# Expert slots: seven-product block multiplication for the second expert matmul and for one slot's first, and accumulating scatters into the output

A Trainium2 kernel in Tile, reviewed for correctness before it was run.

## The reference

~~~python
import numpy as np
import jax
import jax.numpy as jnp
def _softmax(x, axis=-1):
    return jax.nn.softmax(x, axis=axis)
def _gelu(x):
    return jax.nn.gelu(x, approximate=True)
def _silu(x):
    return jax.nn.silu(x)
def _sigmoid(x):
    return jax.nn.sigmoid(x)
def _layernorm(x, axis=-1, eps=1e-05):
    m = jnp.mean(x, axis=axis, keepdims=True)
    v = jnp.var(x, axis=axis, keepdims=True)
    return (x - m) / jnp.sqrt(v + eps)
def _scatter_add(tgt, idx, src, axis=0):
    return tgt.at[idx].add(src)
def _segment_sum(src, seg, n):
    return jax.ops.segment_sum(src, seg, n)
kernel_name = 'mk_flamingo_gated_d1_seqx_r4_717db2'
def setup_inputs(seed: int=0):
    np.random.seed(seed)
    _w = jnp.asarray
    def _rec_inputs():
        import jax
        import jax.numpy as jnp
        _rk = jax.random.key(seed)
        x = -0.0002928 + 1 * jax.random.normal(jax.random.fold_in(_rk, 1), (4, 1024, 256), jnp.float32)
        _lenS = 1024 - jax.random.randint(jax.random.fold_in(_rk, 7), (4,), 0, max(1, 1024 // 4) + 1, jnp.int32)
        _lenS2 = 64 - jax.random.randint(jax.random.fold_in(_rk, 8), (4,), 0, max(1, 64 // 4) + 1, jnp.int32)
        _ctx_1024P = jax.random.normal(jax.random.fold_in(_rk, 11), (4, 16, 256), jnp.float32)
        _ctx_1024c = jax.random.dirichlet(jax.random.fold_in(_rk, 511), 0.3 * jnp.ones((16,), jnp.float32), (4, 64))
        _ctx_1024t = jnp.einsum('bsk,bkd->bsd', _ctx_1024c, _ctx_1024P)
        _ctx_1024t = _ctx_1024t * jax.lax.rsqrt(jnp.mean(jnp.square(_ctx_1024t)) + 1e-12) * 0.953939
        ctx_1024 = -1.39393e-06 + 0.999914 * (_ctx_1024t + 0.3 * jax.random.normal(jax.random.fold_in(_rk, 611), (4, 64, 256), jnp.float32))
        _g = jax.random.normal(jax.random.fold_in(_rk, 9001), (2, 1), jnp.float32)
        _g = jnp.sign(_g) * jnp.maximum(jnp.abs(_g), 1.0) + (_g == 0) * 1.0
        g_xattn = _g[0]
        g_ffn = _g[1]
        return (x, ctx_1024, g_xattn, g_ffn)
    x, ctx_1024, g_xattn, g_ffn = _rec_inputs()
    def _L0_xattn_setup():
        import jax, jax.numpy as jnp
        import numpy as np
        B, L, D_MODEL = (2, 512, 256)
        N_HEADS, D_K = (16, 64)
        key = jax.random.key(seed)
        ks = jax.random.split(key, 8)
        std = float(np.sqrt(2.0 / (D_MODEL + D_K)))
        std_p = float(np.sqrt(1.0 / (N_HEADS * D_K)))
        return {'q': jax.random.normal(ks[0], (B, L, D_MODEL), jnp.float32), 'k': jax.random.normal(ks[1], (B, L, D_MODEL), jnp.float32), 'v': jax.random.normal(ks[2], (B, L, D_MODEL), jnp.float32), 'w_qs': jax.random.normal(ks[3], (N_HEADS, D_MODEL, D_K), jnp.float32) * std, 'w_ks': jax.random.normal(ks[4], (N_HEADS, D_MODEL, D_K), jnp.float32) * std, 'w_vs': jax.random.normal(ks[5], (N_HEADS, D_MODEL, D_K), jnp.float32) * std, 'w_proj': jax.random.normal(ks[6], (D_MODEL, N_HEADS * D_K), jnp.float32) * std_p, 'b_proj': jnp.zeros((D_MODEL,), jnp.float32)}
    _L0_xattn_all = _L0_xattn_setup()
    _L0_xattn_in = {k: v for k, v in _L0_xattn_all.items() if k in ('w_qs', 'w_ks', 'w_vs', 'w_proj', 'b_proj')}
    del _L0_xattn_all
    def _L0_ffn_setup():
        import jax, jax.numpy as jnp
        import numpy as np
        K = 2
        key = jax.random.key(seed)
        k1, k2, k3, k4 = jax.random.split(key, 4)
        B, S, D, E, F = (2, 256, 256, 8, 1024)
        x = jax.random.normal(k1, (B, S, D), dtype=jnp.float32)
        gate_w = jax.random.normal(k2, (E, D), dtype=jnp.float32) * (1.0 / np.sqrt(D))
        w1 = jax.random.normal(k3, (E, D, F), dtype=jnp.float32) * (1.0 / np.sqrt(D))
        w2 = jax.random.normal(k4, (E, F, D), dtype=jnp.float32) * (1.0 / np.sqrt(F))
        return {'x': x, 'gate_w': gate_w, 'w1': w1, 'w2': w2}
    _L0_ffn_all = _L0_ffn_setup()
    _L0_ffn_in = {k: v for k, v in _L0_ffn_all.items() if k in ('gate_w', 'w1', 'w2')}
    del _L0_ffn_all
    return {'x': x, 'ctx_1024': ctx_1024, 'g_xattn': g_xattn, 'g_ffn': g_ffn, 'L0_xattn_w_qs': _L0_xattn_in['w_qs'], 'L0_xattn_w_ks': _L0_xattn_in['w_ks'], 'L0_xattn_w_vs': _L0_xattn_in['w_vs'], 'L0_xattn_w_proj': _L0_xattn_in['w_proj'], 'L0_xattn_b_proj': _L0_xattn_in['b_proj'], 'L0_ffn_gate_w': _L0_ffn_in['gate_w'], 'L0_ffn_w1': _L0_ffn_in['w1'], 'L0_ffn_w2': _L0_ffn_in['w2']}
def reference(x, ctx_1024, g_xattn, g_ffn, L0_xattn_w_qs, L0_xattn_w_ks, L0_xattn_w_vs, L0_xattn_w_proj, L0_xattn_b_proj, L0_ffn_gate_w, L0_ffn_w1, L0_ffn_w2):
    import jax
    import jax.numpy as jnp
    def _L0_xattn_ref(q, k, v, w_qs, w_ks, w_vs, w_proj, b_proj):
        import jax, jax.numpy as jnp
        import numpy as np
        B, L, D_MODEL = (2, 512, 256)
        N_HEADS, D_K = (16, 64)
        qh = jnp.einsum('bld,hdk->hblk', q, w_qs)
        kh = jnp.einsum('bld,hdk->hblk', k, w_ks)
        vh = jnp.einsum('bld,hdk->hblk', v, w_vs)
        attn = jax.nn.softmax(jnp.einsum('hblk,hbmk->hblm', qh, kh), axis=-1)
        out = jnp.einsum('hblm,hbmk->hblk', attn, vh) * qh
        out = out.transpose(1, 2, 0, 3).reshape(q.shape[0], q.shape[1], -1)
        return out @ w_proj.T + b_proj
    def _L0_ffn_ref(x, gate_w, w1, w2):
        import jax, jax.numpy as jnp
        import numpy as np
        K = 2
        D = x.shape[-1]
        xt = x.reshape(-1, D)
        T = xt.shape[0]
        E = gate_w.shape[0]
        logits = jnp.einsum('td,ed->te', xt, gate_w)
        w_topk, sel = jax.lax.top_k(logits, K)
        w_topk = jax.nn.softmax(w_topk.astype(jnp.float32), axis=-1).astype(x.dtype)
        combine = jnp.zeros((T, E), dtype=x.dtype)
        combine = combine.at[jnp.arange(T)[:, None], sel].add(w_topk)
        h = jax.nn.silu(jnp.einsum('td,edf->tef', xt, w1))
        y = jnp.einsum('tef,efd->ted', h, w2)
        out = jnp.einsum('ted,te->td', y, combine)
        return out.reshape(x.shape)
    x = x + jnp.tanh(g_xattn[0]) * _L0_xattn_ref(_layernorm(x, axis=-1), ctx_1024, ctx_1024, L0_xattn_w_qs, L0_xattn_w_ks, L0_xattn_w_vs, L0_xattn_w_proj, L0_xattn_b_proj)
    x = x + jnp.tanh(g_ffn[0]) * _L0_ffn_ref(_layernorm(x, axis=-1), L0_ffn_gate_w, L0_ffn_w1, L0_ffn_w2)
    return x
_drawn_inputs = setup_inputs
def setup_inputs(seed=0):
    import zlib
    import numpy as np
    out = dict(_drawn_inputs(seed))
    spreads = {'L0_xattn_b_proj': (0.0, 0.1)}
    factors = {}
    for name, (base, spread) in spreads.items():
        noise = np.random.default_rng([zlib.crc32(name.encode()), seed]).standard_normal(out[name].shape)
        drawn = base * np.exp(spread * noise) if base else spread * noise
        out[name] = jnp.asarray(drawn.astype(out[name].dtype))
    for name, factor in factors.items():
        out[name] = (out[name] * factor).astype(out[name].dtype)
    return out
~~~

## The kernel before

This version passed the check below.

Parts that the change does not touch are left out, as marked.

~~~python
from contextlib import ExitStack, nullcontext
import concourse.bass as bass
import concourse.tile as tile
from concourse import mybir
from concourse._compat import with_exitstack
from concourse.masks import make_identity
F32 = mybir.dt.float32
I32 = mybir.dt.int32
AF = mybir.ActivationFunctionType
ALU = mybir.AluOpType
AX = mybir.AxisListType
PSUM = bass.MemoryType.PSUM
P = 128
EPS = 1e-5
NOWHERE = 1 << 20
@with_exitstack
def kernel_body(
    ctx: ExitStack,
    tc: tile.TileContext,
    x: bass.AP,
    context: bass.AP,
    g_xattn: bass.AP,
# ... lines 23 to 32 left out
):
    nc = tc.nc
    B, L, D = x.shape
    M = context.shape[1]
    H, _, DK = w_qs.shape
    E, _, F = w1.shape
    assert (D, M, DK, H % 2, F % P) == (256, 64, 64, 0, 0)
    T = 4
    G = T * P
    NG = B * L // G
    GB = L // G
    NP = H // 2
    NC = D // P
    NF = F // P
    N = B * L
    S = 2 * P
    NS = (2 * N + E * (S - 1)) // S
    SPARE = NS - 2 * N // S
    HG = NG // 2
    NA = -(-(2 * HG * G - E * (S - 1)) // S)
    NB = NS - NA
    NW = 8
    OFTEN, RARELY = 21, 23
    BEHIND = 12 * S
    Q = 32
    RW = D + 8
    const = ctx.enter_context(tc.tile_pool(name="const", bufs=1))
    blocks = ctx.enter_context(tc.tile_pool(name="blocks", bufs=1))
    shares = {"group": 8, "weight": 7, "hidden": 2}
    soft = ctx.enter_context(tc.tile_pool(name="soft", bufs=2))
    npool = ctx.enter_context(tc.tile_pool(name="n", bufs=3))
    rows = ctx.enter_context(tc.tile_pool(name="rows", bufs=2))
    work = ctx.enter_context(tc.tile_pool(name="work", bufs=3))
    routed = ctx.enter_context(tc.tile_pool(name="routed", bufs=6))
    small = ctx.enter_context(tc.tile_pool(name="small", bufs=3))
    ps2 = ctx.enter_context(tc.tile_pool(name="ps2", bufs=2, space=PSUM))
    ps1 = ctx.enter_context(tc.tile_pool(name="ps1", bufs=4, space=PSUM))
    def block(shape, name, share):
        return blocks.tile(shape, F32, tag=share, bufs=shares[share], name=name)
    def bank(name, spare=False):
        if spare:
            return ps2.tile([P, 2, 512], F32, tag="ps2", name=name)[:, 0]
        return ps1.tile([P, 512], F32, tag="ps1", name=name)
    xf = x.rearrange("b l d -> (b l) d").rearrange("(g t p) d -> g p t d", p=P, t=T)
    of = out.rearrange("b l d -> (b l) d").rearrange("(g t p) d -> g p t d", p=P, t=T)
    ctx_sb = soft.tile([P, NC, D], F32, tag="pr", name="ctx_sb")
# ... lines 79 to 81 left out
    dram = ctx.enter_context(tc.tile_pool(name="dram", bufs=1, space=bass.MemoryType.DRAM))
    table_rows = E * N + BEHIND
    table = dram.tile([table_rows, RW], F32, tag="table", name="table")
    outf = out.rearrange("b l d -> (b l) d")
    kept = [const.tile([P, T * RW], F32, tag=f"x{g}", name=f"x{g}") for g in range(NG)]
# ... lines 87 to 90 left out
    def later(load):
        for first in first_loads:
            tc.add_manual_dep(
# ... lines 94 to 98 left out
        return load
    def load_heads(w, name, queues, share, heads_of):
        t = block([P, NC, H, DK], name, share)
        def load(heads):
# ... lines 103 to 126 left out
    bias = const.tile([P, D], F32, tag="bias", name="bias")
    nc.sync.dma_start(bias, b_proj.partition_broadcast(P))
    tg = const.tile([P, 2], F32, tag="tg", name="tg")
    nc.sync.dma_start(tg[:, 0:1], g_xattn.partition_broadcast(P))
    nc.sync.dma_start(tg[:, 1:2], g_ffn.partition_broadcast(P))
    W = P // T
    gw = const.tile([P, NC, W], F32, tag="gw", name="gw")
# ... lines 134 to 142 left out
    ident = const.tile([P, P], F32, tag="ident", name="ident")
# ... lines 144 to 146 left out
    eps = const.tile([P, 1], F32, tag="eps", name="eps")
    nc.vector.memset(eps, EPS)
    before = const.tile([P, E, E], F32, tag="before", name="before")
# ... lines 150 to 152 left out
    earlier = const.tile([P, P], F32, tag="earlier", name="earlier")
# ... lines 154 to 157 left out
    ones = const.tile([P, P], F32, tag="ones", name="ones")
    nc.gpsimd.memset(ones, 1.0)
    start_row = const.tile([P, E], F32, tag="start_row", name="start_row")
    nc.gpsimd.iota(start_row, pattern=[[N, E]], base=0, channel_multiplier=0, allow_small_or_imprecise_dtypes=True)
    token = const.tile([P, N // P], I32, tag="token", name="token")
    nc.gpsimd.iota(token, pattern=[[P, N // P]], base=0, channel_multiplier=1)
    edge = const.tile([1, N // P], F32, tag="edge", name="edge")
    nc.gpsimd.iota(edge, pattern=[[P, N // P]], base=0, channel_multiplier=0, allow_small_or_imprecise_dtypes=True)
    slot_no = const.tile([1, NB], F32, tag="slot_no", name="slot_no")
    nc.gpsimd.iota(slot_no, pattern=[[1, NB]], base=0, channel_multiplier=0, allow_small_or_imprecise_dtypes=True)
    next_expert = const.tile([1, 2 * E], F32, tag="next_expert", name="next_expert")
    nc.vector.memset(next_expert, 1.0)
    nc.vector.memset(next_expert[:, E - 1 : E], 1.0 - E)
    taken = const.tile([P, E], F32, tag="taken", name="taken")
# ... lines 172 to 177 left out
    empty = const.tile([P, RW], F32, tag="empty", name="empty")
# ... lines 179 to 182 left out
    def apart(tensor, dma, part=None, behind=()):
# ... lines 184 to 186 left out
        for writer in writers:
            tc.add_manual_dep(
# ... lines 189 to 205 left out
    def ln_stats(groups, name):
        n = len(groups) * T
        mv = small.tile([P, n, 2], F32, tag="mv", name=f"mv_{name}")
        for i in range(n):
            st = small.tile([P, 6], F32, tag="st", name=f"st_{name}_{i}")
# ... lines 211 to 214 left out
        rstd = small.tile([P, n, 1], F32, tag="rstd", name=f"rstd_{name}")
# ... lines 216 to 218 left out
    def ln_norm(g, stats, name):
        mv, rstd = stats[g]
        nT[g] = npool.tile([P, NC, G], F32, tag="nT", name=f"nT_{name}_{g}")
# ... lines 222 to 225 left out
        elif first:
            keep = npool.tile([P, T, D], F32, tag="nT", name=f"keep_{name}_{g}")
        pt = [bank(f"pt_{name}_{g}_{c}", first) for c in range(NC)]
        for t in range(T):
            xn = keep[:, t, :] if keep is not None else work.tile([P, D], F32, tag="xn", name=f"xn_{name}_{g}_{t}")
# ... lines 231 to 245 left out
    def transposed_context():
# ... lines 247 to 254 left out
        ctxT = npool.tile([P, NC, B * M], F32, tag="nT", name="ctxT")
# ... lines 256 to 280 left out
    def values(ctxT):
        n = 512 // P
        for b0 in range(0, B, 2):
            for p0 in range(0, NP, n):
# ... lines 285 to 302 left out
                yield
    def halves(name, share="group"):
        return [block([P, NP // 2, G], f"{name}_{i}", share) for i in range(2)]
    def of_pair(t, p):
# ... lines 307 to 320 left out
    def probabilities(g, t, qT):
        sc = ps2.tile([P, NP // 2, 2, 2, M], F32, tag="ps2", name=f"sc_{g}_{t}")
# ... lines 323 to 331 left out
        mx = small.tile([P, H], F32, tag="mx", name=f"mx_{g}_{t}")
        nc.vector.tensor_reduce(mx, scv, AX.X, ALU.max)
        pr = soft.tile([P, H, M], F32, tag="pr", name=f"pr_{g}_{t}")
# ... lines 335 to 338 left out
        sm = small.tile([P, H], F32, tag="sm", name=f"sm_{g}_{t}")
# ... lines 340 to 344 left out
        return pr
    def transpose_probabilities(g, t, pr, aT):
        prv = pr.rearrange("p (i j) m -> p i (j m)", j=2)
        n = 512 // P
# ... lines 349 to 355 left out
    def attend(g, pairs, qT, aT):
        for q in range(pairs[0] // 2, pairs[-1] // 2 + 1):
            po = [bank(f"po_{g}_{2 * q + j}") for j in range(2)]
            for r in range(2):
                for j in range(2):
                    half = slice(j * M, (j + 1) * M)
                    i = q * 2 + r
                    nc.tensor.matmul(
# ... lines 364 to 366 left out
                        start=True,
                        stop=True,
                    )
            for j in range(2):
                own = of_pair(qT, 2 * q + j)
                nc.vector.tensor_tensor(own, po[j], own, ALU.mult)
    def project(g, qT, t0):
        pp = bank(f"pp_{g}_{t0}").rearrange("p (t d) -> p t d", d=D)
        for i in range(2):
            t = t0 + i
            for p in range(NP):
                nc.tensor.matmul(
                    pp[:, i, :],
                    of_pair(qT, p)[:, t * P : (t + 1) * P],
# ... lines 381 to 387 left out
    R = GB * T
    def scores_of(shape, name):
        return small.tile([P] + shape, F32, tag=name.split("_")[0], bufs=1, name=name)
    def logits(g, lg):
        pl = bank(f"pl_{g}")[:, :P]
        for c in range(NC):
            for t in range(T):
                nc.tensor.matmul(
                    pl[t * W : (t + 1) * W],
                    gw[:, c, :],
                    nT[g][:, c, t * P : (t + 1) * P],
                    start=(c == 0),
                    stop=(c == NC - 1),
                )
        lT = work.tile([P, D], F32, tag="xn", name=f"lT_{g}")[:, :P]
        nc.vector.tensor_copy(lT, pl)
        pt = bank(f"pl_t_{g}")[:, :P]
        nc.tensor.transpose(pt, lT, ident)
        first = g % GB * T
        nc.vector.tensor_copy(
            lg[:, first : first + T], pt.rearrange("p (t w) -> p t w", w=W)[:, :, :E]
        )
    def route(lg, name):
        cmp = soft.tile([P, 2, R, E, E], F32, tag="pr", name=f"cmp_{name}")
        ahead, same = cmp[:, 0], cmp[:, 1]
        shape = [P, R, E, E]
        other = lg.unsqueeze(2).to_broadcast(shape)
        own = lg.unsqueeze(3).to_broadcast(shape)
        nc.vector.tensor_tensor(ahead, other, own, ALU.is_gt)
        nc.vector.tensor_tensor(same, other, own, ALU.is_equal)
        nc.vector.tensor_tensor(same, same, before.unsqueeze(1).to_broadcast(shape), ALU.mult)
        nc.vector.tensor_tensor(ahead, ahead, same, ALU.add)
        rank = scores_of([R, E], f"rank_{name}")
        nc.vector.tensor_reduce(rank, ahead, AX.X, ALU.add)
        chosen = scores_of([R, E], f"chosen_{name}")
        nc.vector.tensor_scalar(chosen, rank, 2.0, None, ALU.is_lt)
        prior = scores_of([R, E], f"prior_{name}")
        for i in range(R):
# ... lines 426 to 428 left out
        nc.vector.tensor_reduce(top, lg, AX.X, ALU.max)
        nc.vector.tensor_tensor(lg, lg, top.unsqueeze(2).to_broadcast([P, R, E]), ALU.subtract)
        nc.scalar.activation(lg, lg, AF.Exp)
        nc.vector.tensor_tensor(lg, lg, chosen, ALU.mult)
        tot = scores_of([R], f"tot_{name}")
        nc.vector.tensor_reduce(tot, lg, AX.X, ALU.add)
        nc.vector.reciprocal(tot, tot)
        nc.vector.tensor_scalar(tot, tot, tg[:, 1:2], None, ALU.mult)
        weight = scores_of([R, E], f"weight_{name}")
        nc.vector.tensor_tensor(
            weight, lg, tot.unsqueeze(2).to_broadcast([P, R, E]), ALU.mult
        )
        return rank, weight, chosen, prior
    def place(groups, routing, name):
        rank, weight, chosen, prior = routing
        pr = bank(f"prow_{name}")[:, : R * E]
        nc.tensor.matmul(pr, earlier, chosen.rearrange("p t e -> p (t e)"), start=True, stop=False)
        nc.tensor.matmul(pr, ones, prior.rearrange("p t e -> p (t e)"), start=False, stop=True)
        row = scores_of([R, E], f"row_{name}")
        nc.vector.tensor_tensor(
            row,
            pr.rearrange("p (t e) -> p t e", e=E),
            start_row.unsqueeze(1).to_broadcast([P, R, E]),
            ALU.add,
        )
        of_choice = soft.tile([P, 2, 2, R, E], F32, tag="pr", name=f"of_choice_{name}")
        for k in range(2):
            nc.vector.scalar_tensor_tensor(of_choice[:, k, 0], rank, float(k), row, ALU.is_equal, ALU.mult)
            nc.vector.scalar_tensor_tensor(of_choice[:, k, 1], rank, float(k), weight, ALU.is_equal, ALU.mult)
        found = small.tile([P, 2, 2, R], F32, tag="found", bufs=1, name=f"found_{name}")
        nc.vector.tensor_reduce(found, of_choice, AX.X, ALU.add)
        to_row = routed.tile([P, 2, R], I32, tag="to_row", bufs=B, name=f"to_row_{name}")
        for k in range(2):
            nc.vector.tensor_scalar(
                to_row[:, k], found[:, k, 0, :], float(RW // 2), float(1 - k), ALU.mult, ALU.add
            )
        return to_row, found
    def weigh(groups, places):
        _, found = places
        for i, g in enumerate(groups):
            for k in range(2):
# ... lines 470 to 472 left out
                )
    def enter(groups, places, k, tiles):
        to_row, _ = places
        part = (slice(2, D + 4), slice(0, D + 2))[k]
        for i in tiles:
            apart(
                "table",
                nc.gpsimd.indirect_dma_start(
                    out=table.rearrange("r (u w) -> (r u) w", w=2),
                    out_offset=bass.IndirectOffsetOnAxis(ap=to_row[:, k, i : i + 1], axis=0),
                    in_=wider_rows[groups[i // T]][:, i % T, part],
                    in_offset=None,
                ),
                f"table{groups[0] // HG}",
                ["cleared"],
            )
    def counts(name):
        pn = bank(f"pn_{name}")[:, :E]
        nc.tensor.matmul(pn, ones, taken, start=True, stop=True)
        count = const.tile([1, E], F32, tag=f"count_{name}", name=f"count_{name}")
        nc.vector.tensor_copy(count, pn[0:1, :])
        return count
    def edges_past(count, step, n, op, name, lowest=0):
        e = count.shape[1]
        full = soft.tile([1, e, n], F32, tag="pr", name=f"full_{name}")
        nc.vector.tensor_tensor(
# ... lines 499 to 503 left out
        past = const.tile([1, e], F32, tag=f"past_{name}", name=f"past_{name}")
        nc.vector.tensor_reduce(past, full, AX.X, ALU.add)
        return past
    def sum_before(slots, name):
        terms = soft.tile([1, E, E], F32, tag="pr", name=f"terms_{name}")
# ... lines 509 to 511 left out
        total = const.tile([1, E], F32, tag=f"total_{name}", name=f"total_{name}")
        nc.vector.tensor_reduce(total, terms, AX.X, ALU.add)
        return total
    def vector(shape, name):
        return const.tile([1] + shape, F32, tag=name, name=name)
    def units_past(n, end, name):
        e = end.shape[1]
        past = soft.tile([1, 2, n, e], F32, tag="pr", name=f"behind_{name}")
        nc.vector.tensor_tensor(
# ... lines 521 to 524 left out
        )
        return past
    def sum_of_past(past, steps, out):
        n, e = past.shape[2:]
        nc.vector.tensor_tensor(
            past[:, 1], past[:, 0], steps.unsqueeze(1).to_broadcast([1, n, e]), ALU.mult
        )
        nc.vector.tensor_reduce(out, past[:, 1], AX.X, ALU.add)
    def early_table():
        count = counts("a")
        nc.vector.tensor_scalar(count, count, -float(S), None, ALU.add)
        slots = edges_past(count, 2, N // S, ALU.is_ge, "a")
        left = sum_before(slots, "a")
        nc.vector.tensor_scalar(left, left, -1.0, float(NA), ALU.mult, ALU.add)
        nc.vector.tensor_scalar(left, left, 0.0, None, ALU.max)
        nc.vector.tensor_tensor(slots, slots, left, ALU.min)
        end = sum_before(slots, "end_a")
        nc.vector.tensor_tensor(end, end, slots, ALU.add)
        skip = vector([E], "skip_a")
        nc.vector.tensor_scalar(skip, slots, -float(S), float(N), ALU.mult, ALU.add)
        past = units_past(NA, end, "a")
        where = vector([2, NA], "where_a")
        nc.vector.tensor_reduce(where[:, 0], past[:, 0], AX.X, ALU.add)
        nc.vector.tensor_scalar(where[:, 0], where[:, 0], float(E - 1), None, ALU.min)
        sum_of_past(past, skip, where[:, 1])
        nc.vector.scalar_tensor_tensor(
            where[:, 1], slot_no[:, :NA], float(S), where[:, 1], ALU.mult, ALU.add
        )
        table = const.tile([1, 2, NA], I32, tag="table_a", name="table_a")
        nc.vector.tensor_copy(table, where)
        return table, slots
    def late_table(done):
        count = counts("b")
        blocks = edges_past(count, 1, N // P, ALU.is_gt, "blocks")
        pairs = edges_past(count, 2, N // S, ALU.is_gt, "pairs")
        nc.vector.tensor_tensor(pairs, pairs, done, ALU.subtract)
        nc.vector.scalar_tensor_tensor(blocks, done, -2.0, blocks, ALU.mult, ALU.add)
        odd = vector([E], "odd")
        nc.vector.scalar_tensor_tensor(odd, pairs, 2.0, blocks, ALU.mult, ALU.subtract)
        whole = vector([E], "whole")
        nc.vector.tensor_tensor(whole, pairs, odd, ALU.subtract)
        units = vector([2, E], "units")
        wide, other = units[:, 0], units[:, 1]
        nc.vector.tensor_tensor(wide, odd, whole, ALU.min)
        nc.vector.tensor_tensor(whole, whole, wide, ALU.subtract)
        nc.vector.scalar_tensor_tensor(other, wide, -2.0, pairs, ALU.mult, ALU.add)
        left = vector([1], "left")
        nc.vector.tensor_reduce(left, wide, AX.X, ALU.add)
        nc.vector.tensor_scalar(left, left, -float(P), float(P * NW), ALU.mult, ALU.add)
        room = edges_past(left, 2, NW // 2, ALU.is_ge, "room", 2)
        nc.vector.tensor_scalar(whole, whole, float(P), None, ALU.mult)
        twos = edges_past(whole, 3, N // S // 3, ALU.is_ge, "twos", 3)
        fit = sum_before(twos, "twos")
        nc.vector.tensor_scalar(fit, fit, -1.0, room, ALU.mult, ALU.add)
        nc.vector.tensor_scalar(fit, fit, 0.0, None, ALU.max)
        nc.vector.tensor_tensor(twos, twos, fit, ALU.min)
        nc.vector.scalar_tensor_tensor(wide, twos, 2.0, wide, ALU.mult, ALU.add)
        nc.vector.scalar_tensor_tensor(other, twos, -3.0, other, ALU.mult, ALU.add)
        start = vector([2 * E + 1], "start")
        nc.vector.scalar_tensor_tensor(start[:, :E], done, float(S), start_row[0:1], ALU.mult, ALU.add)
# ... lines 585 to 588 left out
        skip = vector([2 * E], "skip")
        nc.vector.tensor_tensor(skip, start[:, 1:], start[:, : 2 * E], ALU.subtract)
        flat = units.rearrange("o k e -> o (k e)")
        nc.vector.scalar_tensor_tensor(skip, flat, -float(S), skip, ALU.mult, ALU.add)
        nc.vector.scalar_tensor_tensor(skip[:, :E], wide, -float(P), skip[:, :E], ALU.mult, ALU.add)
        end = vector([2, E], "end")
        nc.vector.tensor_tensor(end[:, 0], sum_before(wide, "wide"), wide, ALU.add)
        nc.vector.tensor_tensor(end[:, 1], sum_before(other, "other"), other, ALU.add)
        n_wide = end[:, 0, E - 1 :]
        nc.vector.tensor_scalar(end[:, 1], end[:, 1], n_wide, None, ALU.add)
        in_use = const.tile([1, 1], I32, tag="in_use", name="in_use")
        nc.vector.tensor_copy(in_use, end[:, 1, E - 1 :])
        past = units_past(NB, end.rearrange("o k e -> o (k e)"), "b")
        where = vector([3, NB], "where_b")
        sum_of_past(past, next_expert, where[:, 0])
        nc.vector.tensor_scalar(where[:, 0], where[:, 0], float(E - 1), None, ALU.min)
        sum_of_past(past, skip, where[:, 1])
        nc.vector.tensor_scalar(where[:, 1], where[:, 1], start[:, 0:1], None, ALU.add)
        nc.vector.scalar_tensor_tensor(where[:, 1], slot_no, float(S), where[:, 1], ALU.mult, ALU.add)
        nc.vector.tensor_scalar(where[:, 2], slot_no, n_wide, float(P), ALU.min, ALU.mult)
        nc.vector.tensor_tensor(where[:, 1], where[:, 1], where[:, 2], ALU.add)
        nc.vector.tensor_scalar(where[:, 2], where[:, 1], float(S - E * N), None, ALU.add)
        wider = vector([NB], "wider")
        nc.vector.tensor_scalar(wider, slot_no, n_wide, None, ALU.is_lt)
        nc.vector.tensor_tensor(where[:, 2], where[:, 2], wider, ALU.mult)
        nc.vector.tensor_scalar(where[:, 2], where[:, 2], float(E * N), None, ALU.add)
        table = const.tile([1, 3, NB], I32, tag="table_b", name="table_b")
        nc.vector.tensor_copy(table, where)
        return table, in_use
    flat = [t[:, : T * D].rearrange("p (t d) -> p t d", d=D) for t in kept]
    inputs = [flat[g][:, i : i + 2] for i in (0, 2) for g in range(HG - 1)], flat[HG:] + flat[2:HG]
    outputs = [
        [flat[HG - 1][:, t] for t in range(T)],
        [flat[0][:, t] for t in range(T)] + [flat[1][:, t] for t in range(2)],
    ]
    def places(s):
        w = s - NA
        n = 3 if is_wide(s) else 2
        late, per_slot = (0, 2) if w < 0 else (1, 3)
        at = s if w < 0 else w
        xin = inputs[late][at % len(inputs[late])][:, :n]
        return xin, [outputs[late][s % 2 * per_slot + t] for t in range(n)]
    issued = []
    def tokens_of(s):
        return HG * G if s < NA else N
    def is_wide(s):
        return NA <= s < NA + NW
    def number(s, row, top):
        of, i = (tables[0], s) if s < NA else (tables[1], s - NA)
        _, values = nc.values_load_multi_w_load_instructions(
            of[0:1, row, i : i + 1],
            engines=[mybir.EngineType.SP],
            min_val=0,
            max_val=top,
            bass_reorder=False,
        )
        return values[0]
    def behind_loads():
        return tc.issue_after(issued[-1]) if issued else nullcontext()
    def load_tokens(s):
        blocks = 3 if is_wide(s) else 2
        ids = routed.tile([P, 3, 2, 2], F32, tag="ids", name=f"ids_{s}")[:, :blocks]
        xin, acc = places(s)
        parts = [(1, 0, 2), (2, 2, 3)][: blocks - 1]
        behind = ["cleared", "table0"] if s < NA else ["cleared", "table0", "table1"]
        assert entered >= (HG if s < NA else NG) * T * 2
        for row, first, last in parts:
            n = (last - first) * P
            with behind_loads():
                r = number(s, row, table_rows - n)
            of = table[bass.ds(r, n), :]
            load = nc.sync.dma_start(
                ids[:, first:last, 0], of[:, 0:2].rearrange("(t p) c -> p t c", p=P)
            )
            apart("table", load, behind=behind)
            with tc.issue_after(load.ins):
                load = nc.sync.dma_start(
                    ids[:, first:last, 1], of[:, D + 2 : D + 4].rearrange("(t p) c -> p t c", p=P)
                )
            apart("table", load, behind=behind)
            for c in range(P // Q):
                with tc.issue_after(load.ins):
                    load = nc.sync.dma_start(
                        xin[c * Q : (c + 1) * Q, first:last].rearrange("j t (i w) -> j (t i) w", w=D // 4),
                        of[:, 2 + c * (D // 4) : 2 + (c + 1) * (D // 4)].rearrange("(i j) w -> j i w", j=Q),
                    )
                apart("table", load, behind=behind)
            issued[:] = [load.ins]
        return ids, xin, acc
    def load_weights(s):
        with behind_loads():
            e = number(s, 0, E - 1)
        w = s - NA
        share = "weight" if s < NA or w % 2 == 0 else "group"
        a = block([P, NC, F], f"w1_{s}", share)
        nc.sync.dma_start(a, w1[bass.ds(e, 1)].rearrange("o (p c) f -> p (o c) f", p=P))
        b = block([P, NF, D], f"w2_{s}", share)
        issued[:] = [
            nc.sync.dma_start(b, w2[bass.ds(e, 1)].rearrange("o (c p) d -> p (o c) d", p=P)).ins
        ]
        return a, b
    def behind_softmax():
        return tc.issue_after(newest[0]) if newest else nullcontext()
    def transposed(s, xin):
        blocks = xin.shape[1]
        pool, tag = (rows, "xT") if blocks == 2 else (npool, "nT")
        xT = pool.tile([P, NC, blocks * P], F32, tag=tag, name=f"xT_{s}")
        nc.vector.transpose(
            xT.rearrange("p c (i j) -> p i c j", j=Q),
            xin.rearrange("p t (i m c) -> p (t i) c m", c=NC, m=Q),
        )
        return xT
    def hidden(s, a, xT):
        n = xT.shape[2]
        if is_wide(s):
            share = "hidden" if (s - NA) % 2 == 0 else "group"
            hT = [block([P, NF // 2, n], f"hT_{s}_{i}", share) for i in range(2)]
        else:
            hT = [block([P, NF, n], f"hT_{s}", "hidden")]
        per_tile = NF // len(hT)
        step = 4 if attention_ends and not is_wide(s) else 2
        for f0 in range(0, NF, step):
            if not attention_ends:
                ph = bank(f"ph_{s}_{f0}").rearrange("p (i n) -> p i n", i=2)
            elif is_wide(s):
                ph = ps2.tile([P, 2, 512], F32, tag="ps2", name=f"ph_{s}_{f0}")[:, :, :n]
            else:
                ph = ps2.tile([P, step, n], F32, tag="ps2", name=f"ph_{s}_{f0}")
            for i in range(step):
                f = f0 + i
                for c in range(NC):
                    nc.tensor.matmul(
                        ph[:, i, :],
                        a[:, c, f * P : (f + 1) * P],
                        xT[:, c, :],
                        start=(c == 0),
                        stop=(c == NC - 1),
                    )
            f1 = f0 % per_tile
            nc.scalar.activation(hT[f0 // per_tile][:, f1 : f1 + step, :], ph, AF.Silu)
            yield hT
    attention_ends = False
    def combine(s, ids, b, y, acc, hT):
        blocks = ids.shape[1]
        n = tokens_of(s)
        of_rows = ids.bitcast(I32)
        nc.vector.tensor_tensor(
            of_rows[:, :, 0, 1:2], of_rows[:, :, 0, 1:2], of_rows[:, :, 1, 0:1], ALU.min
        )
        nc.vector.tensor_tensor(ids[:, :, 0, 0:1], ids[:, :, 0, 0:1], ids[:, :, 1, 1:2], ALU.add)
        behind = [f"slot{s - 1}"] if s else ["out0"]
        if s == NA:
            behind.append("out1")
        for t in range(blocks):
            with behind_softmax():
                gather = nc.gpsimd.indirect_dma_start(
                    out=acc[t],
                    out_offset=None,
                    in_=outf[:n],
                    in_offset=bass.IndirectOffsetOnAxis(ap=of_rows[:, t, 0, 1:2], axis=0),
                    bounds_check=n - 1,
                    oob_is_err=False,
                )
            apart("out", gather, behind=behind)
        if attention_ends:
            py = [bank(f"py_{s}_{t}")[:, :D] for t in range(blocks)]
        else:
            both = bank(f"py_{s}").rearrange("p (t d) -> p t d", d=D)
            py = [both[:, t, :] for t in range(blocks)]
        def add(t):
            nc.vector.tensor_scalar(y[:, t], py[t], ids[:, t, 0, 0:1], None, ALU.mult)
            with behind_softmax():
                nc.gpsimd.tensor_tensor(acc[t], acc[t], y[:, t], ALU.add)
                scatter = nc.gpsimd.indirect_dma_start(
                    out=outf[:n],
                    out_offset=bass.IndirectOffsetOnAxis(ap=of_rows[:, t, 0, 1:2], axis=0),
                    in_=acc[t],
                    in_offset=None,
                    bounds_check=n - 1,
                    oob_is_err=False,
                )
            apart("out", scatter, f"slot{s}")
        each = attention_ends
        per_tile = NF // len(hT)
        for t in range(blocks):
            for f in range(NF):
                nc.tensor.matmul(
                    py[t],
                    hT[f // per_tile][:, f % per_tile, t * P : (t + 1) * P],
                    b[:, f, :],
                    start=(f == 0),
                    stop=(f == NF - 1),
                )
            if each:
                add(t)
            yield
        if not each:
            for t in range(blocks):
                add(t)
    tables = []
    def run_slots(slots):
        ahead = 3
        issued.clear()
        tokens, weights = {}, {}
        def load(s):
            if s in slots:
                weights[s] = load_weights(s)
        def load_next(s):
            if s in slots:
                tokens[s] = load_tokens(s)
        for s in slots[:ahead]:
            load(s)
            load_next(s)
        load_next(slots[0] + ahead)
        yield
        yield
        xT = transposed(slots[0], tokens[slots[0]][1])
        yield
        pending = None
        for s in slots:
            a, b = weights.pop(s)
            ids, xin, acc = tokens.pop(s)
            if s == slots[-1] and pending:
                yield from combine(*pending)
                pending = None
            for hT in hidden(s, a, xT):
                yield
            if s + 1 in slots:
                xT = transposed(s + 1, tokens[s + 1][1])
                yield
            if pending:
                yield from combine(*pending)
            pending = (s, ids, b, xin, acc, hT)
            load(s + ahead)
            load_next(s + ahead + 1)
        yield from combine(*pending)
    ctxT = transposed_context()
    pending_keys = keys(ctxT)
    stats = ln_stats([0], "a0")
    next(pending_keys)
    next(pending_keys)
    next(pending_keys)
    ln_norm(0, stats, "a")
    next(pending_keys)
    stats = ln_stats(list(range(1, GB)), "a1")
    pending_values = values(ctxT)
    held = {}
    def finish(g, step):
        qT, aT = held[g]
        if step == 1:
            attend(g, range(NP // 2, NP), qT, aT)
        elif step >= 2:
            project(g, qT, (step - 2) * 2)
    def leave(g):
        apart("out", nc.scalar.dma_start(of[g], xg[g]), f"out{g // HG}")
    second = {}
    entered = 0
    done = in_use = None
    def after(g, step):
        nonlocal entered
# ... lines 849 to 861 left out
        if step >= 4:
            if step == 4:
                weigh(groups, second["places"])
            first, last = min(6 * (step - 4), 2 * R), min(6 * (step - 3), 2 * R)
            with behind_softmax():
                for i in range(first, last):
                    enter(groups, second["places"], i // R, [i % R])
            entered += last - first
    def placing(g):
        nonlocal done, in_use
        second["places"] = place(list(range(g - GB + 1, g + 1)), second["routing"], f"{g}")
        if g == HG - 1:
            of_slots, done = early_table()
            tables.append(of_slots)
        elif g == NG - 1:
            of_slots, in_use = late_table(done)
            tables.append(of_slots)
    slots = run_slots(range(NA + OFTEN))
    pieces = {HG + 2: (0, 0, 1, 1), HG + 3: (3, 3, 2, 2), HG + 4: (3, 3, 3, 3)}
    last = None
    assert B * (H // 8) == 2 * T
    parts = [
# ... lines 884 to 892 left out
    for g in range(NG + 1):
        attention_ends = g == NG
        if g < NG:
            qT, aT = qTs[g], halves(f"aT_{g}", "hidden" if g % 2 and g + 1 < NG else "group")
            held[g] = (qT, aT)
        for h in parts[g]:
            if h == len(qTs):
                qTs.append(halves(f"qT_{h}"))
        for t in range(T):
            if t == 0 and g >= 2:
                leave(g - 2)
            if g < NG:
                pr = probabilities(g, t, qT)
            if last:
                transpose_probabilities(*last)
            b = (g - GB - 1) // GB
            ends, behind = b * GB + GB - 1, (g - GB - 1) % GB * T + t if b >= 0 else -1
            if behind == T:
                placing(ends)
            if g and t == 1:
                attend(g - 1, range(NP // 2), *held[g - 1])
            for h, pairs in parts[g].items():
                queries(h, qTs[h], pairs[t])
            if 0 <= g - 1 < NG:
                finish(g - 1, t)
            last = (g, t, pr, aT) if g < NG else None
            if g == 0:
                for _ in range(value_parts[t]):
                    next(pending_values)
            if behind >= 0:
                after(ends, behind)
            if g == 0 and t == 1:
                tc.keep_in_program_order(nc.scalar.activation(tg, tg, AF.Tanh))
                tc.keep_in_program_order(
                    nc.gpsimd.tensor_scalar(bias, bias, tg[:, 0:1], None, ALU.mult)
                )
                for h in range(2):
                    add_bias(h)
            if g + 2 < NG:
                if t == 0 and (g + 2) % GB == 0:
                    stats = ln_stats(list(range(g + 2, g + 2 + GB)), f"a{g + 2}")
                elif t == 2:
                    ln_norm(g + 2, stats, "a")
                    add_bias(g + 2)
            if g < 2:
                clear(g * T + t, 2 * T)
            for _ in range(pieces[g][t] if g in pieces else 0):
                next(slots)
    leave(NG - 1)
# ... lines 942 to 950 left out
    _, used = nc.values_load_multi_w_load_instructions(
        in_use[0:1, 0:1], min_val=0, max_val=NB, bass_reorder=False
    )
    with tc.If(used[0] > OFTEN):
        for _ in run_slots(range(NA + OFTEN, NA + RARELY)):
            pass
        with tc.If(used[0] > RARELY):
            for _ in run_slots(range(NA + RARELY, NS)):
                pass
_INS = [
# ... lines 961 to 963 left out
_TRANSPOSED = {"L0_xattn_w_proj", "L0_ffn_gate_w"}
_OUTS = [((4, 1024, 256), "float32")]
def kernel(**inputs):
    import numpy as _np
    import concourse.bacc as _bacc
    import concourse.tile as _tile
    from concourse import mybir as _mybir
    from concourse.bass_utils import run_bass_kernel_spmd as _run
    nc = _bacc.Bacc("TRN2", target_bir_lowering=False, num_devices=1)
    arrays, args = {}, []
    for name in _INS:
        a = _np.asarray(inputs[name])
        a = _np.ascontiguousarray(a.T if name in _TRANSPOSED else a)
        arrays[f"in_{name}_dram"] = a
        args.append(nc.dram_tensor(f"in_{name}_dram", a.shape, _mybir.dt.from_np(a.dtype), kind="ExternalInput").ap())
    for i, (shape, dtype) in enumerate(_OUTS):
        dt = _mybir.dt.from_np(_np.dtype(dtype))
        args.append(nc.dram_tensor(f"out_{i}_dram", shape, dt, kind="ExternalOutput").ap())
    with _tile.TileContext(nc) as tc:
        kernel_body(tc, *args)
    r = _run(nc, [arrays], core_ids=[0])
    return r.results[0]["out_0_dram"]
~~~

## The change

The change cuts TensorE work in the mixture-of-experts slots by forming a 2x2 block product from seven half-size products instead of eight (Winograd's variant). VectorE and GpSimd prepare the block sums, and PSUM banks are accumulated onto a second time to get the last three quarters. It covers the second matmul of the late slots `NA` to `NA + OFTEN - 3`, and the first matmul of slot `NA + 1`. It also replaces the gather, add and scatter of output rows by a single indirect DMA that adds into DRAM, which frees the SBUF tiles that held the gathered rows.

~~~diff
--- before.py
+++ after.py
@@ -616,19 +616,11 @@
         nc.vector.tensor_copy(table, where)
         return table, in_use
     flat = [t[:, : T * D].rearrange("p (t d) -> p t d", d=D) for t in kept]
     inputs = [flat[g][:, i : i + 2] for i in (0, 2) for g in range(HG - 1)], flat[HG:] + flat[2:HG]
-    outputs = [
-        [flat[HG - 1][:, t] for t in range(T)],
-        [flat[0][:, t] for t in range(T)] + [flat[1][:, t] for t in range(2)],
-    ]
     def places(s):
-        w = s - NA
-        n = 3 if is_wide(s) else 2
-        late, per_slot = (0, 2) if w < 0 else (1, 3)
-        at = s if w < 0 else w
-        xin = inputs[late][at % len(inputs[late])][:, :n]
-        return xin, [outputs[late][s % 2 * per_slot + t] for t in range(n)]
+        late, at = (0, s) if s < NA else (1, s - NA)
+        return inputs[late][at % len(inputs[late])][:, : 3 if is_wide(s) else 2]
     issued = []
     def tokens_of(s):
         return HG * G if s < NA else N
     def is_wide(s):
@@ -647,9 +639,9 @@
         return tc.issue_after(issued[-1]) if issued else nullcontext()
     def load_tokens(s):
         blocks = 3 if is_wide(s) else 2
         ids = routed.tile([P, 3, 2, 2], F32, tag="ids", name=f"ids_{s}")[:, :blocks]
-        xin, acc = places(s)
+        xin = places(s)
         parts = [(1, 0, 2), (2, 2, 3)][: blocks - 1]
         behind = ["cleared", "table0"] if s < NA else ["cleared", "table0", "table1"]
         assert entered >= (HG if s < NA else NG) * T * 2
         for row, first, last in parts:
@@ -673,9 +665,9 @@
                         of[:, 2 + c * (D // 4) : 2 + (c + 1) * (D // 4)].rearrange("(i j) w -> j i w", j=Q),
                     )
                 apart("table", load, behind=behind)
             issued[:] = [load.ins]
-        return ids, xin, acc
+        return ids, xin
     def load_weights(s):
         with behind_loads():
             e = number(s, 0, E - 1)
         w = s - NA
@@ -726,10 +718,140 @@
                     )
             f1 = f0 % per_tile
             nc.scalar.activation(hT[f0 // per_tile][:, f1 : f1 + step, :], ph, AF.Silu)
             yield hT
+    def first_by_quarters(s):
+        return s == NA + 1
+        return is_wide(s)
+    def first_sums(s, a, xT):
+        half = NF // 2 * P
+        sa = block([P, 4, half], f"sa_{s}", "group")
+        w = [[a[:, c, f * half : (f + 1) * half] for c in range(NC)] for f in range(2)]
+        h = xT.shape[2] // 2
+        sx = kept[s % 2][:, : 4 * h].rearrange("p (q n) -> p q n", n=h)
+        x = [[xT[:, c, t * h : (t + 1) * h] for t in range(2)] for c in range(NC)]
+        for engine, out_, in0, in1, op in (
+            (nc.gpsimd, sa[:, 0], w[1][0], w[1][1], ALU.add),
+            (nc.gpsimd, sa[:, 1], sa[:, 0], w[0][0], ALU.subtract),
+            (nc.gpsimd, sa[:, 2], w[0][0], w[1][0], ALU.subtract),
+            (nc.gpsimd, sa[:, 3], w[0][1], sa[:, 1], ALU.subtract),
+            (nc.vector, sx[:, 0], x[0][1], x[0][0], ALU.subtract),
+            (nc.vector, sx[:, 1], x[1][1], sx[:, 0], ALU.subtract),
+            (nc.vector, sx[:, 2], x[1][1], x[0][1], ALU.subtract),
+            (nc.vector, sx[:, 3], x[1][0], sx[:, 1], ALU.subtract),
+        ):
+            engine.tensor_tensor(out_, in0, in1, op)
+        return w, x, sa, sx
+    def hidden_by_quarters(s, n, sums):
+        w, x, sa, sx = sums
+        h = n // 2
+        if is_wide(s):
+            share = "hidden" if (s - NA) % 2 == 0 else "group"
+            hT = [block([P, NF // 2, n], f"hT_{s}_{i}", share) for i in range(2)]
+            halves_of = hT
+        else:
+            hT = [block([P, NF, n], f"hT_{s}", "hidden")]
+            halves_of = [hT[0][:, i * NF // 2 : (i + 1) * NF // 2] for i in range(2)]
+        per = 512 // h
+        for f0 in range(0, NF // 2, per):
+            banks = [ps2.tile([P, 2, 512], F32, tag="ps2", name=f"ph_{s}_{f0}_{i}") for i in range(2)]
+            q = [banks[i // 2][:, i % 2, : per * h].rearrange("p (f n) -> p f n", n=h) for i in range(4)]
+            u = soft.tile([P, 2, per * h], F32, tag="pr", name=f"u_{s}_{f0}")
+            u2, u3 = (u[:, i].rearrange("p (f n) -> p f n", n=h) for i in range(2))
+            to = [[halves_of[f][:, f0 : f0 + per, t * h : (t + 1) * h] for t in range(2)] for f in range(2)]
+            def product(to, left, right, onto=False):
+                for f in range(per):
+                    nc.tensor.matmul(
+                        to[:, f, :],
+                        left[:, (f0 + f) * P : (f0 + f + 1) * P],
+                        right,
+                        start=not onto and f == 0,
+                        stop=True,
+                        skip_group_check=onto or f > 0,
+                    )
+            def plus(to, of, other):
+                nc.vector.tensor_tensor(to, of, other, ALU.add)
+            def leave_hidden(f, t, of=None):
+                nc.scalar.activation(to[f][t], to[f][t] if of is None else of, AF.Silu)
+            product(q[0], w[0][0], x[0][0])
+            nc.scalar.copy(u2, q[0])
+            product(q[1], sa[:, 1], sx[:, 1])
+            plus(u2, q[1], u2)
+            product(q[2], sa[:, 2], sx[:, 2])
+            plus(u3, q[2], u2)
+            product(q[3], sa[:, 0], sx[:, 0])
+            plus(to[1][1], q[3], u3)
+            leave_hidden(1, 1)
+            product(q[0], w[0][1], x[1][0], True)
+            leave_hidden(0, 0, q[0])
+            product(q[2], w[1][1], sx[:, 3], True)
+            plus(to[1][0], q[2], u2)
+            leave_hidden(1, 0)
+            product(q[3], sa[:, 3], x[1][1], True)
+            plus(to[0][1], q[3], u2)
+            leave_hidden(0, 1)
+            yield hT
     attention_ends = False
-    def combine(s, ids, b, y, acc, hT):
+    def by_quarters(s):
+        return NA <= s < NA + OFTEN - 2
+    def quarter_sums(s, b, hT):
+        half = [hT[0][:, : NF // 2], hT[0][:, NF // 2 :]] if len(hT) == 1 else hT
+        h = [[half[f][:, :, t * P : (t + 1) * P] for f in range(2)] for t in range(2)]
+        w = [[b[:, f * NF // 2 : (f + 1) * NF // 2, d * P : (d + 1) * P] for d in range(2)] for f in range(2)]
+        sh = block([P, 4, NF // 2, P], f"sh_{s}", "weight")
+        sw = block([P, 4, NF // 2, P], f"sw_{s}", "weight")
+        for out_, in0, in1, op in (
+            (sh[:, 0], h[1][0], h[1][1], ALU.add),
+            (sh[:, 1], sh[:, 0], h[0][0], ALU.subtract),
+            (sh[:, 2], h[0][0], h[1][0], ALU.subtract),
+            (sh[:, 3], h[0][1], sh[:, 1], ALU.subtract),
+            (sw[:, 0], w[0][1], w[0][0], ALU.subtract),
+            (sw[:, 1], w[1][1], sw[:, 0], ALU.subtract),
+            (sw[:, 2], w[1][1], w[0][1], ALU.subtract),
+            (sw[:, 3], w[1][0], sw[:, 1], ALU.subtract),
+        ):
+            nc.vector.tensor_tensor(out_, in0, in1, op)
+        return h, w, sh, sw
+    def pair_of_blocks(s, ids, y, sums, scatter):
+        h, w, sh, sw = sums
+        weight = [ids[:, t, 0, 0:1] for t in range(2)]
+        scaled = [work.tile([P, D], F32, tag="xn", name=f"q_{s}_{i}") for i in range(2)]
+        plain, other = (t.rearrange("p (t d) -> p t d", d=P) for t in scaled)
+        out_of = [[y[:, t, d * P : (d + 1) * P] for d in range(2)] for t in range(2)]
+        def product(to, left, right, onto=False):
+            for f in range(NF // 2):
+                nc.tensor.matmul(
+                    to,
+                    left[:, f, :],
+                    right[:, f, :],
+                    start=not onto and f == 0,
+                    stop=f == NF // 2 - 1,
+                    skip_group_check=onto,
+                )
+        def weighted(to, of, t, plus):
+            nc.vector.scalar_tensor_tensor(to, of, weight[t], plus, ALU.mult, ALU.add)
+        q = [bank(f"q_{s}_{i}")[:, :P] for i in range(4)]
+        product(q[0], h[0][0], w[0][0])
+        for t in range(2):
+            nc.scalar.activation(plain[:, t], q[0], AF.Copy, scale=weight[t])
+        product(q[1], sh[:, 1], sw[:, 1])
+        for t in range(2):
+            weighted(plain[:, t], q[1], t, plain[:, t])
+        product(q[2], sh[:, 2], sw[:, 2])
+        weighted(other[:, 1], q[2], 1, plain[:, 1])
+        product(q[3], sh[:, 0], sw[:, 0])
+        weighted(out_of[1][1], q[3], 1, other[:, 1])
+        yield
+        product(q[0], h[0][1], w[1][0], True)
+        nc.scalar.activation(out_of[0][0], q[0], AF.Copy, scale=weight[0])
+        product(q[2], h[1][1], sw[:, 3], True)
+        weighted(out_of[1][0], q[2], 1, plain[:, 1])
+        scatter(1)
+        product(q[3], sh[:, 3], w[1][1], True)
+        weighted(out_of[0][1], q[3], 0, plain[:, 0])
+        scatter(0)
+        yield
+    def combine(s, ids, b, y, hT, sums):
         blocks = ids.shape[1]
         n = tokens_of(s)
         of_rows = ids.bitcast(I32)
         nc.vector.tensor_tensor(
@@ -738,40 +860,35 @@
         nc.vector.tensor_tensor(ids[:, :, 0, 0:1], ids[:, :, 0, 0:1], ids[:, :, 1, 1:2], ALU.add)
         behind = [f"slot{s - 1}"] if s else ["out0"]
         if s == NA:
             behind.append("out1")
-        for t in range(blocks):
+        def scatter(t):
             with behind_softmax():
-                gather = nc.gpsimd.indirect_dma_start(
-                    out=acc[t],
-                    out_offset=None,
-                    in_=outf[:n],
-                    in_offset=bass.IndirectOffsetOnAxis(ap=of_rows[:, t, 0, 1:2], axis=0),
+                rows_added = nc.gpsimd.indirect_dma_start(
+                    out=outf[:n],
+                    out_offset=bass.IndirectOffsetOnAxis(ap=of_rows[:, t, 0, 1:2], axis=0),
+                    in_=y[:, t],
+                    in_offset=None,
                     bounds_check=n - 1,
                     oob_is_err=False,
-                )
-            apart("out", gather, behind=behind)
+                    compute_op=ALU.add,
+                )
+            apart("out", rows_added, f"slot{s}", behind=behind)
+        def add(t):
+            nc.vector.tensor_scalar(y[:, t], py[t], ids[:, t, 0, 0:1], None, ALU.mult)
+            scatter(t)
+        each = attention_ends
+        per_tile = NF // len(hT)
+        alone = range(blocks)
+        if sums:
+            yield from pair_of_blocks(s, ids, y, sums, scatter)
+            alone = range(2, blocks)
         if attention_ends:
-            py = [bank(f"py_{s}_{t}")[:, :D] for t in range(blocks)]
+            py = {t: bank(f"py_{s}_{t}")[:, :D] for t in alone}
         else:
             both = bank(f"py_{s}").rearrange("p (t d) -> p t d", d=D)
             py = [both[:, t, :] for t in range(blocks)]
-        def add(t):
-            nc.vector.tensor_scalar(y[:, t], py[t], ids[:, t, 0, 0:1], None, ALU.mult)
-            with behind_softmax():
-                nc.gpsimd.tensor_tensor(acc[t], acc[t], y[:, t], ALU.add)
-                scatter = nc.gpsimd.indirect_dma_start(
-                    out=outf[:n],
-                    out_offset=bass.IndirectOffsetOnAxis(ap=of_rows[:, t, 0, 1:2], axis=0),
-                    in_=acc[t],
-                    in_offset=None,
-                    bounds_check=n - 1,
-                    oob_is_err=False,
-                )
-            apart("out", scatter, f"slot{s}")
-        each = attention_ends
-        per_tile = NF // len(hT)
-        for t in range(blocks):
+        for t in alone:
             for f in range(NF):
                 nc.tensor.matmul(
                     py[t],
                     hT[f // per_tile][:, f % per_tile, t * P : (t + 1) * P],
@@ -803,23 +920,26 @@
         yield
         yield
         xT = transposed(slots[0], tokens[slots[0]][1])
         yield
-        pending = None
+        pending = first = None
         for s in slots:
             a, b = weights.pop(s)
-            ids, xin, acc = tokens.pop(s)
+            ids, xin = tokens.pop(s)
             if s == slots[-1] and pending:
                 yield from combine(*pending)
                 pending = None
-            for hT in hidden(s, a, xT):
+            for hT in hidden_by_quarters(s, xT.shape[2], first) if first else hidden(s, a, xT):
                 yield
+            first = None
             if s + 1 in slots:
                 xT = transposed(s + 1, tokens[s + 1][1])
+                if first_by_quarters(s + 1):
+                    first = first_sums(s + 1, weights[s + 1][0], xT)
                 yield
             if pending:
                 yield from combine(*pending)
-            pending = (s, ids, b, xin, acc, hT)
+            pending = (s, ids, b, xin, hT, quarter_sums(s, b, hT) if by_quarters(s) else None)
             load(s + ahead)
             load_next(s + ahead + 1)
         yield from combine(*pending)
     ctxT = transposed_context()
~~~

## The check

The check is the build for the chip, then a run in the instruction-level simulator with its race detector on. The run must end, and the outputs must be finite and agree with the reference within bounds. The ways it can end:

A. it passes
B. a data race: two accesses to the same memory (SBUF, PSUM or DRAM) that nothing orders, a PSUM bank conflict among them
C. a semaphore race: a wait that different increments can meet, or an increment or clear that is not ordered with a wait and can change what the wait sees
D. deadlock or hang: instructions wait on each other for ever, whether the build finds the cycle, the simulator stops, or the run times out
E. NaN or inf turns up in an output or on the way
F. wrong values: finite, but they differ from the reference by more than the check allows
G. a read of memory that was never written or still holds another tile's data, or an access out of bounds
H. the build refuses the kernel: no space, an operand or instruction that the hardware rules do not allow, or a check of the builder such as low-precision accumulation
I. the chip stops the program with an error

## The review, before the run

Constants: NA=9, NB=30, NF=8, NC=2, S=256. Wide slots are 9–16, second-matmul quarters are slots 9–27, and first-matmul quarters are slot 10 only. The second `return is_wide(s)` is dead code.

**Algebra.** `sh` holds S1=A21+A22, S2=S1−A11, S3=A11−A21, S4=A12−S2. `sw` holds T1, T2, T3 and B21−T2, which is −T4.
- `q[0]`=P1, then +A12·B21 gives C11.
- `plain`=U2 and `other[:,1]`=U3. U3+S1T1 gives C22.
- `q[2]`=P7−P4, plus U2, gives C21.
- `q[3]`=P5+P3, plus U2, gives C12.

Each term carries its own token weight. `scatter(1)` follows both halves of row block 1, and `scatter(0)` both halves of block 0. The first layer repeats the scheme with h=192. All values are fp32, so the extra rounding is small.

**PSUM.** In `pair_of_blocks` the four `q` are four separate ps1 banks. Each is started once and read, and `q[0]`, `q[2]` and `q[3]` are then accumulated onto with `start=False`, so the written bits are still set.

In `hidden_by_quarters`, per=2, so 384 columns fit one bank. Only f=0 has `start=True`, which clears the whole bank's bits. f=1 therefore overwrites its own columns and sets their bits, and the later `onto` products add. The Trainium skill's page "PSUM — Partial Sum Buffer" allows exactly this for disjoint columns. Tile orders same-bank accesses, so reads and second products cannot cross.

**Slots of tags.** Sizes fit: `sa`, `sh` and `sw` are 2048 floats, the tags' present maximum. `u` is 768 floats against 1024.
- "weight" (7): at the load of slot 13 the live tiles are a11, b11, sh10, sw10, a13, b13, which is six. b9, sh9 and sw9 go with `combine(9)`, earlier in the code.
- "group" (8): a10, b10, sa10, a12, b12 and two hT_10 make seven. a14 and b14 come after `combine(10)`.
- "hidden" (2): hT_9_1 waits for `combine(8)`, as before the change. That combine depends on nothing in slot 9.
- ps2 (2): each `f0` trip takes both tiles and frees them before the next.
- ps1 (4): `py_s_2` waits only for an earlier `q`.
- "xn" (3): two per slot.

**Reuse of `kept`.** `sx` is `kept[0][:, :768]`. Late inputs use flat 4–7, 2 and 3 only. The last early user is slot 6, whose scatter Tile sees as a reader. `y` is `xin`, already transposed, and its next load waits on the scatter's read.

**Accumulating scatter (least trust).** The skill's page "DMA: Bandwidth & Descriptors" wants accumulation issued from GpSimd, unique indices within one DMA, and no unordered access to the same bytes.
- It is issued by `nc.gpsimd`.
- A slot holds one expert, and a token enters an expert at most once. Padding rows carry an index beyond `bounds_check`.
- `apart("out", rows_added, f"slot{s}", behind=behind)` makes each add wait for every scatter of slot s−1. That chain reaches "out0", and slot 9 adds "out1".
- Scatters inside one slot are unordered but touch different rows. The old scatters were unordered in the same way, and the old gather of one block could overlap another block's scatter.
- `enter` already calls `apart` with both a part and `behind`.

**Mixing of rows.** The block sums combine tokens of block 0 and block 1, so a NaN in a padding row would spread into a valid one. `empty` is `[P, RW]`, a full table row, so padding features are presumably cleared as well as the ids. The clearing lines are not shown.

**Control flow.** From slot 9 on `attention_ends` is true, so `py` is a dict over `alone` and the final `add` loop is skipped. Slots 28 and up, and the `If` parts, take the plain path. `tokens[...][1]` is still `xin`.

**Operands.** `AF.Copy` takes a [P,1] fp32 scale, each VectorE operation has at most one PSUM input, and GpSimd touches only SBUF.

Chances: A 77, B 4, C 1, D 5, E 3, F 4, G 1, H 4, I 1.

Forecast: A

## The result

The version passed the check.

## An earlier try

An earlier version of this change gave wrong values:

~~~text
output 0 (4, 1024, 256): relative error 7.114e-02 (under 2e-2 is asked for); farthest at (2, 483, 70): -3.4289655685424805 for -0.32484468817710876
~~~

From that version to this one:

~~~diff
--- before.py
+++ after.py
@@ -714,19 +714,20 @@
                         a[:, c, f * P : (f + 1) * P],
                         xT[:, c, :],
                         start=(c == 0),
                         stop=(c == NC - 1),
                     )
             f1 = f0 % per_tile
             nc.scalar.activation(hT[f0 // per_tile][:, f1 : f1 + step, :], ph, AF.Silu)
             yield hT
     def first_by_quarters(s):
-        return by_quarters(s)
+        return s == NA + 1
+        return is_wide(s)
     def first_sums(s, a, xT):
         half = NF // 2 * P
         sa = block([P, 4, half], f"sa_{s}", "group")
         w = [[a[:, c, f * half : (f + 1) * half] for c in range(NC)] for f in range(2)]
         h = xT.shape[2] // 2
         sx = kept[s % 2][:, : 4 * h].rearrange("p (q n) -> p q n", n=h)
         x = [[xT[:, c, t * h : (t + 1) * h] for t in range(2)] for c in range(NC)]
         for engine, out_, in0, in1, op in (
             (nc.gpsimd, sa[:, 0], w[1][0], w[1][1], ALU.add),
~~~

## Why

**The shared scratch `sx`, which the earlier try decides.** `sx = kept[s % 2][:, : 4 * h]` borrows a buffer that early slots use as input and as output rows `y`. In `run_slots`, the trip for slot s calls `first_sums(s + 1, ...)`, then `combine(*pending)` for slot s−1, and the next trip reads `sx`. So `sx` of slot k must not overlap the `y` of slot k−2.

With NG=8, HG=4 and NA=9, the early inputs repeat every six slots, and slot 7 gets `flat[1][:, 0:2]`, columns 0–511 of `kept[1]`.

The earlier try had `return by_quarters(s)`, so slot 9 qualified. In the trip of slot 8 its `sx` (h=192) took columns 0–767 of `kept[1]`. Then `combine` of slot 7 wrote `y[:, t]` over columns 0–511. That destroys `sx[:, 0]`, `sx[:, 1]` and 128 of the 192 columns of `sx[:, 2]` before slot 9 multiplies with them. Tile orders these overlapping writes and reads in code order, so nothing races and nothing is NaN. Three of the four quarters of slot 9's hidden layer are simply wrong. That fits the reported finite error of 7.114e-02.

The passing version has `return s == NA + 1`. Slot 10 uses `kept[0]`, filled in the trip of slot 9. The `combine` that follows is slot 8's, whose `y` is `flat[2][:, 0:2]`. The last `y` in `kept[0]` is slot 6's, combined earlier, in the trip of slot 7. The `y` of every late slot lies in flat 4–7, 2 or 3.

**PSUM reuse.** `start=not onto and f == 0` clears a bank's written bits once. In slot 10 two column groups of 192 share a bank. The second finds its bits clear and overwrites, and the later `onto` products find them set and add. The Trainium skill's "PSUM — Partial Sum Buffer" page describes this. A start flag on every f would clear the first group's bits, and its `onto` product would then overwrite instead of add (not run).

**The block algebra.** For the second product, `q[0]` gives C11. U2 sits in `plain`, scaled by each token's own weight, and the other three quarters add to it. A flipped sign in one sum would give finite wrong values in up to three quarters (not run).

**The accumulating scatter.** `apart("out", rows_added, f"slot{s}", behind=behind)` places every add behind the previous slot's adds, and through that chain behind "out0" and, from slot `NA` on, behind "out1". A token's two experts land in different slots, so two slots can add to one row. Without `behind`, no other line printed here would order those adds when the two slots are neighbours (not run).

**Tile slots.** From the trip of slot 9 on, counted in code order, the "weight" tag peaks at six of seven tiles, first at the load of slot 13, and "group" at seven of eight, in the trip of slot 10. Early slots already fill "weight" to seven of seven, as before the change.

**Not settled.** The pass covers the drawn inputs only. No run removes just slot 9 from the earlier rule, so first-layer quarters in slots 11–27 are neither cleared nor convicted. By reading, their `sx` overlaps no live `y`. The bodies of `apart` and of the table clearing are left out above.

## On a chip

The accumulating scatter now carries every slot's result. The Trainium skill's "DMA: Bandwidth & Descriptors" page says an accumulate reads its destination and writes it later with nothing holding the bytes between, so the chip depends on the waits that `apart` sets up being real completion waits. Whether a chip skips out-of-bounds padding rows in an accumulating scatter as the simulator does is not shown.

## The review in hindsight

The forecast was right. The paragraph that bears on the earlier failure is the one on reuse of `kept`. It fixed `sx` as `kept[0][:, :768]`, found slot 6 as the last early user, and noted that `y` is `xin`. With the order of the trips added, those facts show slot 10's sums intact. The earlier failure is found the same way, since slot 7's `combine` writes `kept[1]` while slot 9's sums are there.

That paragraph is thin for the place it matters most. It says Tile sees slot 6's scatter as a reader, but such ordering alone does not keep the values right. What counts is that `combine` of slot 6 stands in code before `first_sums` of slot 10 and no `combine` or token load writing `kept[0]` stands between the sums and their use. The review did not write out that order. It named the accumulating scatter as the place of least trust, while the earlier try broke in the first-layer path, where returning to the rule for slots 9–27 changes the answer.

## What to carry to other kernels

When scratch borrows a buffer with another owner, list in code order every write by that owner between the scratch's fill and its last read, slot by slot, including owners whose output is written late by a software pipeline. A framework that orders overlapping accesses can turn such a clash into wrong finite values, with no race reported. Check the first trips after a change of phase separately: here the rotation was safe for slot 10 and clashed for slot 9.
